# Perceiver layer: cross-attention over 12544 keys, second attention, expert network

A Trainium2 kernel in raw Bass, and a series of changes to it. Each change is traced through the code, then its result is given.

The kernel streams 12544 keys in 49 steps of 256; for each step PE projects keys and values into `k_bank` and `v_bank`, ACT and DVE split or copy them out, and DMAs place the keys in the ring `kT`. PE also multiplies each step's keys by the queries in numbered units, which `early_max` and `step_max` reduce to per-step maxima, and `block_max` joins these into one maximum per block of 4 or 5 steps. Five steps later (`LAG`) `scores` writes score banks, `exponential` reads them on ACT, and `weighted_values` sums the weighted values of a block in `pv_bank`. At the end `turn_part` transposes the twelve block sums into three reused banks, where DVE merges them with weights from the block maxima. Each engine runs its own program in order, and counting semaphores such as `mx_done`, `mx_read`, `sc_done`, `exp_ready` and `pv_done` order every hand-over of a bank.

## The inputs

The reference program's inputs, by name, type and shape:

~~~text
x: float32 [1, 128, 256]
ctx_1024: float32 [1, 12544, 256]
L0_xattn_Wq: float32 [256, 256]
L0_xattn_bq: float32 [256]
L0_xattn_Wk: float32 [256, 256]
L0_xattn_bk: float32 [256]
L0_xattn_Wv: float32 [256, 256]
L0_xattn_bv: float32 [256]
L0_xattn_Wo: float32 [256, 256]
L0_xattn_bo: float32 [256]
L0_attn_wg_w: float32 [256, 256]
L0_attn_wg_b: float32 [256]
L0_attn_wq_w: float32 [256, 256]
L0_attn_wq_b: float32 [256]
L0_attn_wk_w: float32 [256, 256]
L0_attn_wk_b: float32 [256]
L0_attn_wv_w: float32 [256, 256]
L0_attn_wv_b: float32 [256]
L0_attn_out_w: float32 [256, 256]
L0_attn_out_b: float32 [256]
L0_ffn_attn_norm_w: float32 [256]
L0_ffn_ffn_norm_w: float32 [256]
L0_ffn_wq: float32 [256, 256]
L0_ffn_wk: float32 [256, 256]
L0_ffn_wv: float32 [256, 256]
L0_ffn_wo: float32 [256, 256]
L0_ffn_router_w: float32 [256, 8]
L0_ffn_w1: float32 [8, 256, 512]
L0_ffn_w3: float32 [8, 256, 512]
L0_ffn_w2: float32 [8, 512, 256]
L0_ffn_freqs_cis: float32 [512, 16]
~~~

## The kernel

This version passes the check below. Parts that the changes do not touch are left out, as marked.

~~~python
from contextlib import ExitStack
import concourse.bass as bass
from concourse import mybir
F32 = mybir.dt.float32
F32R = mybir.dt.float32r
I32 = mybir.dt.int32
ALU = mybir.AluOpType
ACT = mybir.ActivationFunctionType
AX_X = mybir.AxisListType.X
P = 128
D = 256
DC = D // P
H = 16
HD = D // H
VW = HD + 1
PAIRS = H // 2
KEYS = 12544
SK = 256
NS = KEYS // SK
BS = 4
NB = NS // BS
LONGEST = NS - (NB - 1) * BS
LAG = BS + 1
LAST = NS - 1 + LAG
RING = 8
VRING = 10
CRING = 4
EARLY = 3
UNITS = 8
EARLY_UNITS = 4
GROUPS = 4
GH = H // GROUPS
PROBS = 12
EXPERTS = 8
INNER = 512
IC = INNER // P
SCALE = 0.25
MASKED = -4.0e9
EPS_LN, EPS_RMS, EPS_Z = 1e-5, 1e-6, 1e-6
WEIGHTS = ["xq", "xk", "xv", "xo", "aq", "ak", "av", "ag", "ao", "fq", "fk", "fv", "fo"]
BIASES = ["bxq", "bxv", "bxo", "baq", "bak", "bav", "bag", "bao", "anw", "fnw"]
C_ID, C_BM, C_CA, C_HM, C_LT = 0, 128, 256, 384, 392
C_N = C_LT + EXPERTS * EXPERTS
def block_of(n):
    return min(n // BS, NB - 1)
def first_step(b):
    return b * BS
def last_step(b):
    return NS - 1 if b == NB - 1 else b * BS + BS - 1
def units_ahead(n):
    early = min(n, LAG)
    return EARLY_UNITS * early + UNITS * (n - early)
def score_banks(k):
    late = k >= 8 * (NS - LAG)
    return [(k + a) % (4 if late else 3) for a in range(2)]
COUNTING = [
# ... lines 57 to 59 left out
    "kh_ready",
    "kl_ready",
    "kt_load0",
    "kt_load1",
    "v_done",
    "k_half",
    "v_half",
    "val_ready",
    "mx_done",
    "mx_read",
    "mparts_ready",
    "bmax_ready",
# ... lines 72 to 81 left out
ONCE = [
# ... lines 83 to 95 left out
LOADS = ["ld_x", "ld_const", "ld_q", "ld_k", "ld_v", "ld_ctx0", "ld_ctx1", "ld_ctx2", "ld_ctx3", "ld_small", "ld_tail",
         "ld_experts0", "ld_experts1", "ld_experts2", "ld_experts3", "experts_loaded", "stored"]
def perceiver_layer(nc, dr, out):
    ctx = ExitStack()
    with ctx:
        def sb(name, shape, dt=F32):
            return ctx.enter_context(nc.sbuf_tensor(name, shape, dt))
        S = {n: ctx.enter_context(nc.semaphore(n)) for n in COUNTING + ONCE + LOADS + ["dve_chain"]}
# ... lines 104 to 110 left out
        ones = sb("ones", [P, 1])
        bmax = sb("bmax", [P, NB, H])
        small = sb("small", [P, 512])
        merged_t = sb("merged", [P, H * VW])
        m_scale = sb("m_scale", [P, 1])
        bweight = small[:, 2 * HD:2 * HD + NB * H].rearrange("p (b h) -> p b h", h=H)
        xn = sb("xn", [P, D])
        xnT = sb("xnT", [P, DC, P])
# ... lines 119 to 122 left out
        ARENA = 187 * 1024 - 128
# ... lines 124 to 130 left out
                size *= n
            h = nc.alloc_sbuf_tensor_at(name, shape, dt, offset=at[0])
            at[0] += (size + 31) // 32 * 32
            assert at[0] <= arena_end, (name, at[0] - arena_end)
            return h
        kT = place("kT", [P, RING, PAIRS, SK], F32R)
        val = place("val", [P, VRING, 2, H, VW])
        qmat = [place(f"qmat{i}", [P, PAIRS, P], F32R) for i in range(2)]
        qM = place("qM", [P, PAIRS, P], F32R)
        probs_start = at[0]
        probs = [place(f"probs{i}", [P, GH, P]) for i in range(PROBS)]
        tail_start = at[0]
        ctxT = [place(f"ctxT{i}", [P, DC, SK]) for i in range(CRING)]
        cparts = [place(f"cparts{i}", [P, 2, DC, SK], F32R) for i in range(2)]
        wk = place("wk", [P, 2, DC, D], F32R)
        wv = place("wv", [P, 2, DC, D], F32R)
        temps_start = at[0]
        kst = [place(f"kst{i}", [P, 2, 2 * SK], F32R) for i in range(2)]
        parts = place("parts", [P, NB, GROUPS * P])
        parts_start = temps_start + 2 * 4096
        at[0] = parts_start
        w = {n: place("w_" + n, [P, DC, D]) for n in ("xk", "xv", "xq")}
        qparts = place("qparts", [P, PAIRS, 2, 4, HD], F32R)
        qnat = place("qnat", [P, D])
        warm = place("warm", [P, P])
        at[0] = tail_start
        for n in WEIGHTS[3:]:
            w[n] = place("w_" + n, [P, DC, D])
        assert at[0] <= temps_start
        at[0] = arena_start
        weights_start = at[0]
        w13 = [place(n, [P, EXPERTS, DC, INNER]) for n in ("w1", "w3")]
        low13 = [nc.alloc_sbuf_tensor_at(n, [P, EXPERTS, DC, INNER], F32R, offset=weights_start + i * EXPERTS * DC * INNER * 4)
                 for i, n in enumerate(("low1", "low3"))]
        w2 = place("w2", [P, EXPERTS, IC, D])
        assert at[0] <= probs_start
        high13 = nc.alloc_sbuf_tensor_at("high13", [P, 2, 2, DC, INNER], F32R, offset=probs_start)
        at[0] = probs_start + 2 * 2 * DC * INNER * 4
        pT = place("pT", [P, H, P])
        assert at[0] <= tail_start
        at[0] = temps_start
        ta = place("ta", [P, 2 * D])
        tb = place("tb", [P, 2 * D])
        tc = place("tc", [P, 2 * D])
        sm = place("sm", [P, H, P])
        kbd = place("kbd", [P, DC, H // DC, P])
        oT = place("oT", [P, GROUPS, P])
        vaug = place("vaug", [P, H, VW])
        kvr = place("kvr", [P, DC, P + H // DC])
        x1, x2, xl, hres = (place(n, [P, D]) for n in ("x1", "x2", "xl", "hres"))
        fin = place("fin", [P, D])
        share = place("share", [P, EXPERTS, 1])
        tparts = place("tparts", [P, 2, DC, P], F32R)
        B = [ctx.enter_context(nc.psum_tensor(f"bank{i}", [P, 512], F32)) for i in range(2)]
        mx = ctx.enter_context(nc.psum_tensor("maxima", [P, 1024], F32))
        mx_bank = [mx[:, 0:512], mx[:, 512:1024]]
        sc = ctx.enter_context(nc.psum_tensor("scores", [P, 1536], F32))
        B = B + mx_bank + [sc[:, 512 * i:512 * (i + 1)] for i in range(3)]
        B = B + [ctx.enter_context(nc.psum_tensor("weighted", [P, 512], F32))]
        k_bank, v_bank, sc_bank, pv_bank = B[0], B[1], B[4:7], B[7]
        late_bank = sc_bank + [B[0]]
        turn_bank = [B[2], B[3], B[1]]
        ident = const[:, C_ID:C_ID + P]
        def bv(first, n=1):
            i = BIASES.index(first)
            return bias[:, i:i + n, :]
        def per_head(v, n):
            return v.unsqueeze(2).broadcast_to([v.shape[0], v.shape[1], n])
        def over_heads(v, n):
            return v.unsqueeze(1).broadcast_to([v.shape[0], n, v.shape[1]])
        block = ctx.enter_context(nc.Block())
        @block.sync
        def _(sp):
            def weight(name):
                return w[name][:, :, :], dr["w_" + name].rearrange("(c p) n -> p c n", p=P)
            def ctx_load(n):
                if n >= CRING:
                    sp.wait_ge(S["cl_ready"], n - CRING + 1)
                sp.dma_start(ctxT[n % CRING][:, :, :], dr["ctxT"][n]).then_inc(S[f"ld_ctx{n % CRING}"], 16)
            def keys_place(n):
                sp.wait_ge(S["kl_ready"], n + 1)
                sp.wait_ge(S["pool_kt"], min(n + 1, RING))
                if n >= RING:
                    sp.wait_ge(S["sc_done"], 8 * (n - RING) + 8)
                for a in range(2 if n else 1):
                    for seg, part in enumerate((0, 1, 0)):
                        row = 64 * a + HD * seg
                        sp.dma_start(kT[row:row + HD, n % RING, :, :].bitcast(F32).rearrange("d (i t) k -> d i (t k)", t=2),
                                     kst[n % 2][64 * a:64 * a + 64, part, :].bitcast(F32)
                                     ).then_inc(S[f"kt_load{n % 2}"], 16)
            def max_rows(b):
                sp.wait_ge(S["mt_read"], b + 1)
                sp.wait_ge(S["pool_qmat"], min(b, 1) + 1)
                if b >= 2:
                    sp.wait_ge(S["sc_done"], 8 * last_step(b - 2) + 8)
                for a in range(2):
                    row = 64 * a + 3 * HD
                    sp.dma_start(qmat[b % 2][row:row + 2, :, :].bitcast(F32),
                                 maxT[2 * PAIRS * a:2 * PAIRS * (a + 1), :].bitcast(F32)
                                 ).then_inc(S["max_rows"], 16)
            sp.dma_start(x[:, :], dr["x"]).then_inc(S["ld_x"], 16)
            sp.dma_start(*weight("xk")).then_inc(S["ld_k"], 16)
            ctx_load(0)
            sp.dma_start(const[:, 0:P], dr["const"][:, 0:P]).then_inc(S["ld_const"], 16)
            sp.dma_start(kbias[:, :], dr["kbias"]).then_inc(S["ld_k"], 16)
            sp.dma_start(*weight("xq")).then_inc(S["ld_q"], 16)
            early = 2 * D
            biases = bias[:, :, :].rearrange("p n d -> p (n d)")
            sp.dma_start(biases[:, 0:early], dr["biases"][0:early].partition_broadcast(P)).then_inc(S["ld_q"], 16)
            ctx_load(1)
            sp.dma_start(*weight("xv")).then_inc(S["ld_v"], 16)
            for n in range(2, CRING):
                ctx_load(n)
            for t in range(-2, NS + 1):
                if CRING <= t + 6 < NS:
                    ctx_load(t + 6)
                for b in range(NB):
                    if t == last_step(b) + 1:
                        max_rows(b)
                if t + 2 < NS:
                    keys_place(t + 2)
                if t == LAG:
                    sp.dma_start(biases[:, early:], dr["biases"][early:].partition_broadcast(P)).then_inc(S["ld_small"], 16)
# ... lines 254 to 279 left out
            def context_low(n):
                pool.wait_ge(S["ch_ready"], n + 1)
                pool.tensor_tensor(cparts[n % 2][:, 1, :, :], ctxT[n % CRING][:, :, :],
                                   cparts[n % 2][:, 0, :, :].bitcast(F32), ALU.subtract
                                   ).then_inc(S["cl_ready"], 1)
            def key_ones(r):
                pool.memset(kT[:, r, :, :].bitcast(F32), 1.0).then_inc(S["pool_kt"], 1)
            def queries(b):
                if b == 0:
                    pool.wait_ge(S["dve_q0"], 1)
                    pool.wait_ge(S["act_q0"], 1)
                pool.tensor_copy(qmat[b][:, :, :], qM[:, :, :]).then_inc(S["pool_qmat"], 1)
# ... lines 292 to 313 left out
        def _(act):
            def context_high(n):
                act.wait_ge(S[f"ld_ctx{n % CRING}"], 16 * (n // CRING) + 16)
                if n >= 2:
                    act.wait_ge(S["v_done"], n - 1)
                act.activation(cparts[n % 2][:, 0, :, :], ctxT[n % CRING][:, :, :], ACT.Copy
                               ).then_inc(S["ch_ready"], 1)
# ... lines 321 to 328 left out
            def values_out(n):
                act.wait_ge(S["v_done"], n + 1)
                if n >= VRING:
                    act.wait_ge(S["pv_done"], 2 * (n - VRING) + 2)
                act.activation(val[:, n % VRING, :, :, 0:HD].rearrange("p j h d -> p (j h) d"),
                               v_bank[:, :].rearrange("p (g d) -> p g d", d=HD), ACT.Copy).then_inc(S["val_ready"], 1)
            def first_keys_half():
                act.wait_ge(S["kl_ready"], 1)
                act.wait_ge(S["pool_kt"], 1)
                for seg, part in enumerate((0, 1, 0)):
                    row = 64 + HD * seg
                    act.dma_start(kT[row:row + HD, 0, :, :].bitcast(F32).rearrange("d (i t) k -> d i (t k)", t=2),
                                  kst[0][64:128, part, :].bitcast(F32)).then_inc(S["kt_load0"], 16)
            def exponential(n, q):
                k = 8 * n + q
                act.wait_ge(S["sc_done"], k + 1)
                if k >= PROBS:
                    act.wait_ge(S["pv_done"], (k - PROBS) // GROUPS + 1)
                act.activation(probs[k % PROBS][:, :, :], (late_bank if n >= NS - LAG else sc_bank)[score_banks(k - q % 2)[q % 2]][:, :].rearrange("p (h q) -> p h q", q=P),
                               ACT.Exp).then_inc(S["exp_ready"], 1)
            def max_turned(b):
                act.wait_ge(S["mt_done"], b + 1)
                if b >= 1:
                    act.wait_ge(S["max_rows"], 32 * b)
                act.activation(maxT[:, :], v_bank[0:32, 0:P], ACT.Copy).then_inc(S["mt_read"], 1)
            def part_out(b):
                act.wait_ge(S["pv_done"], 2 * last_step(b) + 2)
                act.activation(parts[:, b, :], pv_bank[:, :], ACT.Copy).then_inc(S["part_ready"], 1)
# ... lines 357 to 375 left out
            for t in range(LAST + 2):
                n = t - LAG
                if t == NS:
                    act.wait_ge(S["dve_dmax"], 1)
                    act.activation(bweight[:, :, :], bweight[:, :, :], ACT.Exp).then_inc(S["act_bw"], 1)
                    part_out(NB - 2)
                if t + 2 < NS:
                    keys_high(t + 2)
                    values_out(t + 2)
                if t + 4 < NS:
                    context_high(t + 4)
                for b in range(NB - 1):
                    if t == last_step(b) + 1:
                        max_turned(b)
                for b in range(NB):
                    if n - 1 == last_step(b) and t != NS:
                        part_out(b)
# ... lines 393 to 412 left out
            def highs(e, i):
                for which in range(2):
                    for c in range(DC):
                        last = act.activation(high13[:, i, which, c, :], w13[which][:, e, c, :], ACT.Copy)
                    last.then_inc(S["act_m_high"], 1)
# ... lines 418 to 423 left out
            def sigmoid(e, i):
                act.wait_ge(S["pe_m_h1"], e + 1)
                if not isinstance(e, int) or e >= 2:
                    act.wait_ge(S["dve_m_g"], e - 1)
                act.activation(sig[i], B[i][:, :], ACT.Sigmoid, scale=m_scale[:, :]).then_inc(S["act_m_sig"], 1)
            def gated_out(e, i, loaded=None):
                if loaded is not None:
                    act.wait_ge(S["experts_loaded"], loaded)
                act.wait_ge(S["pe_m_gT"], e + 1)
                if not isinstance(e, int) or e >= 2:
                    act.wait_ge(S["pe_m_down"], e - 1)
                act.activation(gT[i], B[4 + i][:, :], ACT.Copy).then_inc(S["act_m_gT"], 1)
# ... lines 436 to 453 left out
        def _(pe):
            def transpose_d(src, bank, done):
                for c in range(DC):
                    last = pe.transpose(bank[:, c * P:(c + 1) * P], src[:, c * P:(c + 1) * P], ident)
                last.then_inc(S[done], 1)
            def project(srcT, names, bank):
                for i, name in enumerate(names):
                    for c in range(DC):
                        last = pe.matmul(bank[:, i * D:(i + 1) * D], srcT[:, c, :], w[name][:, c, :],
                                         start=(c == 0), stop=(c == DC - 1))
                return last
            products = [(pw, pc, c) for pw, pc in ((0, 0), (1, 0), (0, 1)) for c in range(DC)]
            def keys(n, t, half):
                if (t, half) == (0, 0):
# ... lines 468 to 471 left out
                    if n >= 1:
                        pe.wait_ge(S["kl_ready"], n)
                for i in range(3 * half, 3 * half + 3):
                    pw, pc, c = products[i]
# ... lines 476 to 481 left out
            def values(n, j, half):
                if (j, half) == (0, 0) and n >= 1:
                    pe.wait_ge(S["val_ready"], n)
                for i in range(3 * half, 3 * half + 3):
                    pw, pc, c = products[i]
# ... lines 487 to 490 left out
            def keys_placed(n):
                pe.wait_ge(S[f"kt_load{n % 2}"], 96 * (n // 2) + 96)
            top, low = slice(0, 64), slice(64, 128)
            def keys_product(n, swapped, i):
                t, (pw, pc, c) = i // 6, products[i % 6]
                rows, cols = (top, low)[swapped], slice(t * SK, (t + 1) * SK)
                if not swapped and i == 0:
                    pe.wait_ge(S["kl_ready"], n)
                if swapped and i == 0:
                    pe.wait_ge(S["k_half"], n - EARLY + 1)
# ... lines 501 to 506 left out
            def values_product(n, swapped, i):
                j, (pw, pc, c) = i // 6, products[i % 6]
                rows, cols = (low, top)[swapped], slice(j * D, (j + 1) * D)
                if not swapped and i == 0:
                    turned = [b for b in range(NB - 1) if last_step(b) == n - 4]
                    if turned:
                        pe.wait_ge(S["mt_read"], turned[0] + 1)
                    else:
                        pe.wait_ge(S["val_ready"], n)
                if swapped and i == 0:
                    pe.wait_ge(S["v_half"], n - EARLY + 1)
# ... lines 518 to 521 left out
            def project_both(n, swapped, first, end):
                for i in range(first, end):
                    if swapped:
                        values_product(n, True, i)
                        keys_product(n, True, i)
                    else:
                        keys_product(n, False, i)
                        values_product(n, False, i)
            def max_product(n, u, i):
                a, m, unit = u % 2, u // 2, units_ahead(n) + u
                p, late = 2 * m + i, n + 3 >= NS
                if i == 0 and late and m >= 2:
                    pe.wait_ge(S["mx_read"], unit - 3)
                elif i == 0 and late and m == 1:
                    if n + 3 == NS:
                        pe.wait_ge(S[("kl_ready", "val_ready")[a]], NS)
                    else:
                        pe.wait_ge(S["mx_read"], unit - 3)
                elif i == 0 and late and n + 3 > NS:
                    pe.wait_ge(S["mx_read"], unit - 3)
                elif i == 0:
                    pe.wait_ge(S["mx_read"], unit - 1)
                rows = (top, low)[a]
                bank = (k_bank, v_bank)[a] if late and m % 2 else mx_bank[a]
                last = pe.matmul(bank[:, i * SK:(i + 1) * SK], qM[rows, p, :], kT[rows, n % RING, p, :],
                                 start=True, stop=True)
                if i == 1:
                    last.then_inc(S["mx_done"], 1)
            def early_maxima(n, m):
                unit = units_ahead(n) + m
                if m == 0 and n == 0:
                    keys_placed(0)
                if unit >= 2:
                    pe.wait_ge(S["mx_read"], unit - 1)
                for i in range(2):
                    for a, rows in enumerate((top, low)):
# ... lines 558 to 562 left out
                last.then_inc(S["mx_done"], 1)
            def maxima_both(n, m):
                if m == 0 and n + 2 >= NS:
                    keys_placed(n)
                max_product(n, 2 * m, 0)
                max_product(n, 2 * m + 1, 0)
                if m == 0 and n + 3 < NS:
                    pe.wait_ge(S["cl_ready"], n + 4)
                for b in range(NB):
                    if m == 1 and n == first_step(b) + LAG:
                        pe.wait_ge(S["max_rows"], 32 * (b + 1))
                max_product(n, 2 * m, 1)
                max_product(n, 2 * m + 1, 1)
            def fill(n):
                for _ in range(n):
                    pe.matmul(sc_bank[2][:, 0:SK], ident_r[top, :], qM[top, 0:2, :], start=True, stop=True)
            def turn_max(b):
                pe.wait_ge(S["mparts_ready"], 2 * b + 2)
                if b < NB - 1:
                    pe.wait_ge(S["val_ready"], last_step(b) + 4)
                else:
                    pe.wait_ge(S["kl_ready"], NS)
                bank = v_bank if b < NB - 1 else k_bank
                pe.transpose(bank[:, 0:P].bitcast(F32R), maxparts[:, :, :, :].rearrange("q a s p -> q (a s p)"),
                             ident_r[:, :]).then_inc(S["mt_done"], 1)
            def scores(n, s):
                b, j, half = block_of(n), s // 2, s % 2
                k = 8 * n + 2 * s
                if n == first_step(b) and s == 0 and n + LAG >= NS:
                    pe.wait_ge(S["max_rows"], 32 * (b + 1))
                if k == 0:
                    pe.wait_ge(S["mx_read"], units_ahead(LAG))
                elif n < NS - LAG or k == 8 * (NS - LAG) + 2:
                    pe.wait_ge(S["exp_ready"], k - 1)
                elif k == 8 * (NS - LAG):
                    pe.wait_ge(S["exp_ready"], k)
                else:
                    pe.wait_ge(S["exp_ready"], k - 2)
                for r in range(GH):
                    p = GH * half + r
                    for a, rows in enumerate((top, low)):
                        last = pe.matmul((late_bank if n >= NS - LAG else sc_bank)[score_banks(k)[a]][:, r * P:(r + 1) * P], kT[rows, n % RING, p, j * P:(j + 1) * P],
                                         qmat[b % 2][rows, p, :], start=True, stop=True)
                        if r == GH - 1:
                            last.then_inc(S["sc_done"], 1)
            def weighted_values(n, j):
                b, ch = block_of(n), 2 * n + j
                first, last_chunk = ch == 2 * first_step(b), ch == 2 * last_step(b) + 1
                if first and b > 0:
                    pe.wait_ge(S["part_ready"], b)
                if ch == 0:
                    pe.wait_ge(S["dve_pvzero"], 1)
                for g in range(GROUPS):
                    pe.wait_ge(S["exp_ready"], GROUPS * ch + g + 1)
                    for r in range(GH):
                        last = pe.matmul(pv_bank[32 * r:32 * r + VW, g * P:(g + 1) * P], val[:, n % VRING, j, GH * g + r, :],
                                         probs[(GROUPS * ch + g) % PROBS][:, r, :], start=(first and g == 0), stop=last_chunk,
                                         skip_group_check=True)
                last.then_inc(S["pv_done"], 1)
            def keep_busy(n):
                for _ in range(n):
                    pe.matmul(B[6][:, 0:P], ident, ident, start=True, stop=True)
            def turn_part(b):
                pe.wait_ge(S["part_ready"], b + 1)
                if b == 0:
                    pe.wait_ge(S["ld_small"], 64)
                    pe.wait_ge(S["mx_read"], units_ahead(NS) - 3)
                if b == 1:
                    pe.wait_ge(S["mx_read"], units_ahead(NS) - 2)
                if b == 2:
                    pe.wait_ge(S["mx_read"], units_ahead(NS))
                if b >= 3:
                    pe.wait_ge(S["dve_partT_read"], b - 2)
                for g in range(GROUPS):
                    last = pe.transpose(turn_bank[b % 3][:, g * P:(g + 1) * P], parts[:, b, g * P:(g + 1) * P], ident)
                last.then_inc(S["pe_partT"], 1)
            def warm_up(n):
                for _ in range(n):
                    pe.matmul(B[6][:, 0:P], warm[:, :], warm[:, :], start=True, stop=True)
            pe.wait_ge(S["dve_warm"], 1)
            warm_up(16)
            pe.wait_ge(S["ld_const"], 16)
            pe.wait_ge(S["dve_xn"], 1)
            transpose_d(xn, B[4], "pe_xnT")
            warm_up(6)
            pe.wait_ge(S["dve_wkvl"], 1)
            for t in range(2):
                for half in range(2):
                    keys(0, t, half)
            pe.wait_ge(S["dve_xnT"], 1)
            pe.wait_ge(S["ld_q"], 32)
            project(xnT, ["xq"], B[5]).then_inc(S["pe_q"], 1)
            for t in range(2):
                for half in range(2):
                    keys(1, t, half)
            pe.wait_ge(S["act_ident"], 1)
            pe.wait_ge(S["dve_qparts"], 1)
            for i in range(2):
                for p in range(PAIRS // 2):
                    last = pe.transpose(mx_bank[i][:, p * P:(p + 1) * P].bitcast(F32R),
                                        qparts[:, PAIRS // 2 * i + p, :, :, :].rearrange("q a s d -> q (a s d)"),
                                        ident_r[:, :])
                last.then_inc(S["pe_qT"], 1)
            pe.wait_ge(S["dve_wkvl"], 2)
            for n in range(2):
                for j in range(2):
                    for half in range(2):
                        values(n, j, half)
            for t in range(2):
                for half in range(2):
                    keys(2, t, half)
            pe.wait_ge(S["dve_q0"], 1)
            pe.wait_ge(S["act_q0"], 1)
            for j in range(2):
                for half in range(2):
                    values(2, j, half)
            for t in range(LAST + 2):
                n = t - LAG
                if t < LAG:
                    early_maxima(t, 0)
                    early_maxima(t, 1)
                    for b in range(NB - 1):
                        if t == last_step(b) + 1:
                            turn_max(b)
                    fill(12)
                    project_both(t + 3, False, 0, 6)
                    early_maxima(t, 2)
                    project_both(t + 3, False, 6, 12)
                    project_both(t + 3, True, 0, 4)
                    early_maxima(t, 3)
                    project_both(t + 3, True, 4, 12)
                    continue
                if t < NS:
                    maxima_both(t, 0)
                    if t + 3 > NS:
                        maxima_both(t, 1)
                    if n >= 1:
                        weighted_values(n - 1, 0)
                        weighted_values(n - 1, 1)
                    for b in range(NB - 1):
                        if t == last_step(b) + 1:
                            turn_max(b)
                    if t + 3 < NS:
                        maxima_both(t, 1)
                        scores(n, 0)
                        project_both(t + 3, False, 0, 4)
                        for i in range(2):
                            max_product(t, 4, i)
                            values_product(t + 3, False, 4 + i)
                        scores(n, 1)
                        for i in range(2):
                            keys_product(t + 3, False, 4 + i)
                            max_product(t, 5, i)
                        project_both(t + 3, False, 6, 12)
                        scores(n, 2)
                        for i in range(2):
                            max_product(t, 6, i)
                            keys_product(t + 3, True, i)
                        for i in range(2):
                            values_product(t + 3, True, i)
                            max_product(t, 7, i)
                        project_both(t + 3, True, 2, 6)
                        scores(n, 3)
                        project_both(t + 3, True, 6, 12)
                    else:
                        if t + 3 == NS:
                            maxima_both(t, 1)
                        scores(n, 0)
                        maxima_both(t, 2)
                        scores(n, 1)
                        maxima_both(t, 3)
                        scores(n, 2)
                        scores(n, 3)
                    continue
                if t == NS:
                    turn_part(0)
                    turn_part(1)
                    turn_max(NB - 1)
                    weighted_values(n - 1, 0)
                    weighted_values(n - 1, 1)
                    turn_part(2)
                    turn_part(3)
                if n < NS:
                    scores(n, 0)
                    scores(n, 1)
                if t > NS:
                    weighted_values(n - 1, 0)
                    weighted_values(n - 1, 1)
                if n < NS:
                    for b in range(4 + 2 * (t - NS), 6 + 2 * (t - NS)):
                        if b < NB - 1:
                            turn_part(b)
                    scores(n, 2)
                    scores(n, 3)
            turn_part(NB - 1)
            keep_busy(8)
            pe.wait_ge(S["dve_att"], 1)
            transpose_d(xn, B[0], "pe_attT")
            keep_busy(3)
            pe.wait_ge(S["dve_attT"], 1)
            pe.wait_ge(S["ld_tail"], 16 * (len(WEIGHTS) - 3))
            project(xnT, ["xo"], B[1]).then_inc(S["pe_xo"], 1)
            keep_busy(6)
            pe.wait_ge(S["dve_a_xn"], 1)
            transpose_d(xn, B[0], "pe_a_xnT")
            keep_busy(3)
            pe.wait_ge(S["dve_a_xnT"], 1)
            project(xnT, ["aq", "ak"], B[1]).then_inc(S["pe_a_proj"], 1)
            project(xnT, ["av", "ag"], B[2]).then_inc(S["pe_a_proj"], 1)
            keep_busy(2)
            pe.wait_ge(S["dve_a_qkv"], 1)
            transpose_d(ta, B[3], "pe_a_qT")
            pe.wait_ge(S["dve_a_vg"], 1)
            for c in range(DC):
                pe.matmul(B[4][:, c * D:c * D + P], ta[:, D + c * P:D + (c + 1) * P], tb[:, c * P:(c + 1) * P],
                          start=True, stop=True)
                last = pe.matmul(B[4][:, c * D + P:c * D + P + 1], ta[:, D + c * P:D + (c + 1) * P], ones[:, :],
                                 start=True, stop=True)
            last.then_inc(S["pe_a_kv"], 1)
            keep_busy(6)
            pe.wait_ge(S["dve_a_kvr"], 1)
            for c in range(DC):
                last = pe.matmul(B[5][:, c * D:c * D + P + H // DC], xnT[:, c, :], kvr[:, c, :], start=True, stop=True)
            last.then_inc(S["pe_a_num"], 1)
            keep_busy(7)
            pe.wait_ge(S["dve_a_out"], 1)
            transpose_d(xn, B[0], "pe_a_outT")
            keep_busy(3)
            pe.wait_ge(S["dve_a_outT"], 1)
            project(xnT, ["ao"], B[1]).then_inc(S["pe_a_o"], 1)
            keep_busy(6)
            pe.wait_ge(S["dve_c_xn"], 1)
            transpose_d(xn, B[0], "pe_c_xnT")
            keep_busy(3)
            pe.wait_ge(S["dve_c_xnT"], 1)
            project(xnT, ["fq", "fk"], B[1]).then_inc(S["pe_c_proj"], 1)
            project(xnT, ["fv"], B[2]).then_inc(S["pe_c_proj"], 1)
            keep_busy(6)
            pe.wait_ge(S["dve_c_qk"], 1)
            for i in range(2):
                for c in range(DC):
                    last = pe.transpose((B[3], B[5])[i][:, c * P:(c + 1) * P], ta[:, (1 - i) * D + c * P:(1 - i) * D + (c + 1) * P],
                                        ident)
                last.then_inc(S["pe_c_qkT"], 1)
            keep_busy(3)
            for c in range(DC):
                for u in range(2):
                    if (c, u) == (0, 0):
                        pe.wait_ge(S["act_c_qT"], 1)
                    pe.wait_ge(S["dve_c_kbd"], 2 * c + u + 1)
                    pe.matmul(B[4 + 2 * c + u][:, :], xnT[:, c, :], kbd[:, c, GH * u:GH * (u + 1), :],
                              start=True, stop=True).then_inc(S["pe_c_scores"], 1)
            for g in range(GROUPS):
                pe.wait_ge(S["act_c_exp"], g + 1)
                for h in range(GH):
                    last = pe.transpose(B[g][:, h * P:(h + 1) * P], sm[:, GH * g + h, :], ident)
# ... lines 819 to 862 left out
            def turn(e, i):
                pe.wait_ge(S["dve_m_g"], e + 1)
                if not isinstance(e, int) or e >= 2:
                    pe.wait_ge(S["act_m_gT"], e - 1)
                for k in range(IC):
                    last = pe.transpose(B[4 + i][:, k * P:(k + 1) * P], sm[:, 8 + 4 * i + k, :], ident)
                last.then_inc(S["pe_m_gT"], 1)
# ... lines 870 to 894 left out
        def _(dve):
            links = [0]
            def link(ins):
                links[0] += 1
                ins.then_inc(S["dve_chain"], 1)
                dve.wait_ge(S["dve_chain"], links[0])
            def root_guess(v, y):
                link(dve.tensor_scalar(y.bitcast(I32), v.bitcast(I32), -0.5, float(0x5F3759DF), ALU.mult, ALU.add))
            def root_steps(minus_half_v, y, tmp):
                for _ in range(3):
                    link(dve.tensor_scalar(tmp, y, y, minus_half_v, ALU.mult, ALU.mult))
                    link(dve.tensor_scalar(y, tmp, 1.5, y, ALU.add, ALU.mult))
            def moments(src):
                link(dve.bn_stats(small[:, 0:6], src))
                link(dve.bn_aggr(small[:, 6:8], small[:, 0:6]))
# ... lines 910 to 913 left out
            def variance():
                dve.tensor_scalar(ln_half, var, EPS_LN, -0.5, ALU.add, ALU.mult)
                link(dve.tensor_scalar(ln_var, var, EPS_LN, None, ALU.add))
            def layernorm(dst, src):
                moments(src)
                variance()
                root_guess(ln_var, ln_root)
                root_steps(ln_half, ln_root, ln_tmp)
                return dve.tensor_scalar(dst, src, mean, ln_root, ALU.subtract, ALU.mult)
            def turned(dst, bank, pe_signal, signal):
                dve.wait_ge(S[pe_signal], 1)
                dve.tensor_copy(dst[:, :, :], bank[:, 0:D].rearrange("p (c n) -> p c n", n=P)).then_inc(S[signal], 1)
            def keys_low(n):
                dve.wait_ge(S["kh_ready"], n + 1)
                for t in range(2):
                    cols = slice(t * SK, (t + 1) * SK)
                    last = dve.scalar_tensor_tensor(kst[n % 2][:, 1, cols], k_bank[:, cols], kbias[:, t:t + 1],
                                                    kst[n % 2][:, 0, cols].bitcast(F32), ALU.add, ALU.subtract)
                last.then_inc(S["kl_ready"], 1)
            def early_max(n, m):
                dve.wait_ge(S["mx_done"], units_ahead(n) + m + 1)
                heads = stepmax[:, n - first_step(block_of(n)), :].rearrange("q (a p) -> q a p", a=2)
                both = (mx, sc)[m % 2][:, 0:1024].rearrange("p (a i k) -> p a i k", a=2, i=2)
                dve.tensor_reduce(heads[:, :, 2 * m:2 * m + 2], both, AX_X, ALU.max).then_inc(S["mx_read"], 1)
            def step_max(n, u):
                a, m = u % 2, u // 2
                dve.wait_ge(S["mx_done"], units_ahead(n) + u + 1)
                heads = stepmax[:, n - first_step(block_of(n)), PAIRS * a:PAIRS * (a + 1)]
                bank = (k_bank, v_bank)[a] if n + 3 >= NS and m % 2 else mx_bank[a]
                dve.tensor_reduce(heads[:, 2 * m:2 * m + 2], bank[:, :].rearrange("p (i k) -> p i k", i=2),
                                  AX_X, ALU.max).then_inc(S["mx_read"], 1)
            def block_max(b):
                dve.wait_ge(S["mx_read"], units_ahead(last_step(b) + 1))
                count = last_step(b) + 1 - first_step(b)
                dve.tensor_reduce(bmax[:, b, :], stepmax[:, 0:count, :].rearrange("p s h -> p h s"), AX_X, ALU.max
# ... lines 949 to 959 left out
            def last_max_turned():
                dve.wait_ge(S["mt_done"], NB)
                dve.wait_ge(S["max_rows"], 32 * (NB - 1))
                dve.tensor_copy(maxT[:, :], k_bank[0:32, 0:P]).then_inc(S["mt_read"], 1)
            dve.memset(warm[:, :], 0.0).then_inc(S["dve_warm"], 1)
# ... lines 965 to 992 left out
            for t in range(NS + 1):
                for b in range(NB):
                    if t == last_step(b) + 1:
                        block_max(b)
# ... lines 997 to 1008 left out
            dve.wait_ge(S["ld_small"], 64)
            dve.wait_ge(S["bmax_ready"], NB)
            link(dve.tensor_reduce(small[:, 16:32], bmax[:, :, :].rearrange("p b h -> p h b"), AX_X, ALU.max))
            for a in range(2):
                heads = bweight[:, :, :].rearrange("p b (u a r) -> p b u a r", u=2, a=2)[:, :, :, a, :]
                top = small[:, 16 + PAIRS * a:16 + PAIRS * (a + 1)].rearrange("p (u r) -> p u r", u=2)
                last = dve.tensor_tensor(heads, bmax[:, :, PAIRS * a:PAIRS * (a + 1)].rearrange("p b (u r) -> p b u r", u=2),
                                         top.unsqueeze(1).broadcast_to([P, NB, 2, GH]), ALU.subtract)
            last.then_inc(S["dve_dmax"], 1)
            dve.wait_ge(S["act_bw"], 1)
            merged = merged_t[:, :].rearrange("p (h v) -> p h v", v=VW)
            piece = small[:, 224:224 + H * VW].rearrange("p (h v) -> p h v", v=VW)
            for b in range(NB):
                dve.wait_ge(S["pe_partT"], b + 1)
                bank = turn_bank[b % 3][:, :].rearrange("p (h v) -> p h v", v=P // GH)[:, :, 0:VW]
                ins = dve.tensor_tensor(merged if b == 0 else piece, bank, per_head(bweight[:, b, :], VW), ALU.mult)
                ins.then_inc(S["dve_partT_read"], 1)
# ... lines 1026 to 1115 left out
            def masked(g):
                dve.wait_ge(S["pe_c_scores"], g + 1)
                dve.tensor_tensor(sm[:, GH * g:GH * (g + 1), :], B[4 + g][:, :].rearrange("p (h k) -> p h k", k=P),
                                  over_heads(const[:, C_CA:C_CA + P], GH), ALU.add).then_inc(S["dve_c_masked"], 1)
            def row_max(g):
                dve.wait_ge(S["dve_c_masked"], g + 1)
                dve.tensor_reduce(small[:, 16 + GH * g:16 + GH * (g + 1)], sm[:, GH * g:GH * (g + 1), :], AX_X, ALU.max
                                  ).then_inc(S["dve_c_max"], 1)
            def minus_max(g):
                dve.wait_ge(S["dve_c_max"], g + 1)
                dve.tensor_scalar(small[:, 48 + GH * g:48 + GH * (g + 1)], small[:, 16 + GH * g:16 + GH * (g + 1)],
                                  -SCALE, None, ALU.mult).then_inc(S["dve_c_sub"], 1)
# ... lines 1128 to 1163 left out
            E = EXPERTS
# ... lines 1165 to 1184 left out
            def low(e, i, which):
                dve.wait_ge(S["act_m_high"], 2 * e + (which + 1))
                dve.tensor_tensor(low13[which][:, e, :, :], w13[which][:, e, :, :],
                                  high13[:, i, which, :, :].bitcast(F32), ALU.subtract
                                  ).then_inc(S["dve_m_low"], 1)
# ... lines 1190 to 1213 left out
MATRICES = {"w_xq": ("L0_xattn_Wq", True), "w_xk": ("L0_xattn_Wk", True), "w_xv": ("L0_xattn_Wv", True),
# ... lines 1215 to 1219 left out
VECTORS = {"bxq": "L0_xattn_bq", "bxv": "L0_xattn_bv", "bxo": "L0_xattn_bo",
# ... lines 1221 to 1232 left out
def key_columns(a):
    n = a.ndim - 1
    lead = tuple(range(n))
    parted = a.reshape(a.shape[:-1] + (2, 2, 2, 2, HD))
    return parted.transpose(lead + (n + 3, n + 1, n + 4, n, n + 2)).reshape(a.shape)
def query_columns(a):
    n = a.ndim - 1
    lead = tuple(range(n))
    parted = a.reshape(a.shape[:-1] + (2, 2, GH, HD))
    return parted.transpose(lead + (n, n + 2, n + 1, n + 3)).reshape(a.shape)
def kernel(**inputs):
# ... lines 1244 to 1260 left out
    dr = {n: nc.dram_tensor(f"in_{n}", a.shape, mybir.dt.from_np(a.dtype), kind="ExternalInput").ap()
          for n, a in arrays.items()}
    out = nc.dram_tensor("out", (P, D), F32, kind="ExternalOutput").ap()
# ... lines 1264 to 1267 left out
~~~

## The check

Each version is built for the chip and then run in the instruction-level simulator with its race detector on. The run must end, and the outputs must be finite and agree with the reference within bounds. A version can fail by a data race (a PSUM bank conflict among them), a semaphore race, a deadlock, NaN or inf, wrong values, a read of memory that it has not written, or a refusal by the build. The simulator fills memory that was never written with NaN and refuses most reads of bytes that still belong to an earlier tile.

## Change 1, to the kernel above

~~~diff
--- before.py
+++ after.py
@@ -726,12 +726,16 @@
                         project_both(t + 3, True, 6, 12)
                     else:
                         if t + 3 == NS:
-                            maxima_both(t, 1)
-                        scores(n, 0)
+                            pe.wait_ge(S["kl_ready"], NS)
+                            pe.wait_ge(S["val_ready"], NS)
+                        fill(4)
+                        scores(n, 1)
+                        fill(2)
                         maxima_both(t, 2)
-                        scores(n, 1)
+                        fill(2)
+                        scores(n, 2)
+                        fill(4)
                         maxima_both(t, 3)
-                        scores(n, 2)
                         scores(n, 3)
                     continue
                 if t == NS:
@@ -744,16 +748,17 @@
                     turn_part(3)
                 if n < NS:
                     scores(n, 0)
-                    scores(n, 1)
                 if t > NS:
-                    weighted_values(n - 1, 0)
                     weighted_values(n - 1, 1)
                 if n < NS:
-                    for b in range(4 + 2 * (t - NS), 6 + 2 * (t - NS)):
-                        if b < NB - 1:
-                            turn_part(b)
+                    scores(n, 1)
+                    if 4 + 2 * (t - NS) < NB - 1:
+                        turn_part(4 + 2 * (t - NS))
                     scores(n, 2)
+                    weighted_values(n, 0)
                     scores(n, 3)
+                    if 5 + 2 * (t - NS) < NB - 1:
+                        turn_part(5 + 2 * (t - NS))
             turn_part(NB - 1)
             keep_busy(8)
             pe.wait_ge(S["dve_att"], 1)
~~~

In the last projection-free steps and after, the change adds `fill` calls, swaps `maxima_both(t, 1)` for two waits, drops a `scores(n, 0)`, and reorders `scores`, `weighted_values` and `turn_part`. Two things are to be checked: whether `fill` writes `sc_bank[2]` only after `exponential` has read it, and whether `mx_done` and `sc_done` still reach every count that `step_max` and `exponential` await.

At `t = 46`, `n` is 41. The last writer of `sc_bank[2]` before the first `fill(4)` is `scores(40, 3)`: its `k` is 326, and `326 % 3` is 2. `weighted_values(40, 1)` stands ahead of that fill and waits for `exp_ready` 328, so this bank has been read. The `fill(4)` after `scores(n, 2)` is a fault: `k = 332` also lands on `sc_bank[2]`, and no wait separates the fill from the unread scores. PE stops before it.

Through `scores(40, 3)`, `sc_done` is 8 * 41 = 328. With `scores(n, 0)` gone, PE comes to `scores(41, 1)`, `k = 330`, and waits for `exp_ready` `k - 1` = 329. The values of `k` from 0 to 327 give 328 counts; the next, `exponential(41, 0)`, waits for `sc_done` 329. Only `scores` raises `sc_done`, and its next increment is behind PE's wait.

DVE stands too: `maxima_both(46, 0)` left `mx_done` at 350, `step_max(46, 2)` waits for 351, and every later unit is behind PE. The three engines deadlock.

Verdict: it deadlocks.

Result: the version deadlocked.

~~~text
DeadlockException: Deadlock detected!
simulate(): machine quiescent with 60 timeline(s) still parked — deadlock:
  core 0 I-11815: parked on SemWait { wait: SyncWait { sync_type: semaphore, id: 111, ant_name: Some("mx_done"), wait_mode: sem_ge_imm, wait_value: Some(351), wait_reg: None }, receive_overhead_ns: 7 }
  core 0 I-11817: parked on DeviceAcquire { device: Engine { engine: DVE, component: WAIT_STAGE }, role: OTHER, parts: DeviceParts { mask: 65535, mode: 0 } }
  core 0 I-11819: parked on DeviceAcquire { device: Engine { engine: DVE, component: WAIT_STAGE }, role: OTHER, parts: DeviceParts { mask: 65535, mode: 0 } }
  core 0 I-11821: parked on DeviceAcquire { device: Engine { engine: DVE, component: WAIT_STAGE }, role: OTHER, parts: DeviceParts { mask: 65535, mode: 0 } }
[cut]
~~~

## Change 2, to the kernel above

~~~diff
--- before.py
+++ after.py
@@ -189,7 +189,7 @@
         B = B + [ctx.enter_context(nc.psum_tensor("weighted", [P, 512], F32))]
         k_bank, v_bank, sc_bank, pv_bank = B[0], B[1], B[4:7], B[7]
         late_bank = sc_bank + [B[0]]
-        turn_bank = [B[2], B[3], B[1]]
+        turn_bank = [B[1], B[2], B[3]]
         ident = const[:, C_ID:C_ID + P]
         def bv(first, n=1):
             i = BIASES.index(first)
@@ -626,10 +626,8 @@
                 pe.wait_ge(S["part_ready"], b + 1)
                 if b == 0:
                     pe.wait_ge(S["ld_small"], 64)
-                    pe.wait_ge(S["mx_read"], units_ahead(NS) - 3)
+                    pe.wait_ge(S["mx_read"], units_ahead(NS) - 1)
                 if b == 1:
-                    pe.wait_ge(S["mx_read"], units_ahead(NS) - 2)
-                if b == 2:
                     pe.wait_ge(S["mx_read"], units_ahead(NS))
                 if b >= 3:
                     pe.wait_ge(S["dve_partT_read"], b - 2)
@@ -694,7 +692,7 @@
                     continue
                 if t < NS:
                     maxima_both(t, 0)
-                    if t + 3 > NS:
+                    if t + 3 >= NS:
                         maxima_both(t, 1)
                     if n >= 1:
                         weighted_values(n - 1, 0)
@@ -725,8 +723,6 @@
                         scores(n, 3)
                         project_both(t + 3, True, 6, 12)
                     else:
-                        if t + 3 == NS:
-                            maxima_both(t, 1)
                         scores(n, 0)
                         maxima_both(t, 2)
                         scores(n, 1)
~~~

The change reorders `turn_bank` to start at `B[1]`, regroups the `mx_read` waits in `turn_part`, and issues `maxima_both(t, 1)` before `weighted_values` at `t + 3 == NS`. Two things are to be checked: whether each `mx_read` count in `turn_part` covers the last `step_max` read of the bank it overwrites, and whether the earlier `maxima_both` writes `k_bank` and `v_bank` only after `keys_low` and `values_out` have read them.

`units_ahead(NS)` is 20 + 8 * 44 = 372, so step 48 holds units 364 to 371. `max_product` puts `u = 4` on `B[2]`, `u = 5` on `B[3]`, `u = 6` on `k_bank` (`B[0]`) and `u = 7` on `v_bank` (`B[1]`). `step_max` raises `mx_read` once per unit, so 371 counts the read of `u = 6`, and only 372 counts that of `u = 7`. `turn_part(0)` now writes `turn_bank[0]`, which is `B[1]`, after a wait for 371. Its other waits are on `part_ready` and `ld_small`, which do not count that read. PE may transpose into `B[1]` while DVE reduces it, a bank collision by the Trainium skill's page "PSUM — Partial Sum Buffer". `B[2]` and `B[3]` are covered by the wait for 372 at `b == 1`.

At step 46 the moved call waits for `kl_ready` 49 before `k_bank` and for `val_ready` 49 before `v_bank`. `keys_low(48)` and `values_out(48)` raise those on their reads, so that place holds. The race is on `B[1]`.

Verdict: it fails with a data race.

Result: the version failed with a data race.

~~~text
PsumBankConflict: PSUM bank conflict (core 0): PE WRITE(bank1) and the earlier DVE READ(bank1) both use PSUM bank 1, partitions 0-31, and nothing orders them: the earlier instruction is DVE instruction #526 and engine PE is only synchronized with DVE instructions through #525. Two engines may not access one 2048-byte PSUM bank within the same 32-partition quadrant at the same time, reads included and whether or not their bytes overlap (here partitions 0-127 on DVE and 0-127 on PE): the bank is one single-ported RAM per partition and the hardware does not arbitrate. On trn2 the NEFF runs to completion and NRT reports TRAINIUM_NC_ERROR_TYPE_PSUM_COLLISION (NRT_EXEC_COMPLETED_WITH_ERR, code 1004), a colliding read can return corrupted data and a colliding Activation or DVE write is mostly dropped; measured for every pairing of a PE write, an Activation read or write and a DVE read or write in one block, clean across quadrants and across banks. Order the two with a semaphore wait, or put them on different banks. (neuron-cc's scheduler fences such pairs, in a pass concourse does not run; Tile serializes the accesses to each PSUM bank.)
[cut]
~~~

## Change 3, to the kernel above

~~~diff
--- before.py
+++ after.py
@@ -694,17 +694,15 @@
                     continue
                 if t < NS:
                     maxima_both(t, 0)
-                    if t + 3 > NS:
-                        maxima_both(t, 1)
                     if n >= 1:
                         weighted_values(n - 1, 0)
                         weighted_values(n - 1, 1)
                     for b in range(NB - 1):
                         if t == last_step(b) + 1:
                             turn_max(b)
+                    maxima_both(t, 1)
+                    scores(n, 0)
                     if t + 3 < NS:
-                        maxima_both(t, 1)
-                        scores(n, 0)
                         project_both(t + 3, False, 0, 4)
                         for i in range(2):
                             max_product(t, 4, i)
~~~

The change places one `maxima_both(t, 1)` and one `scores(n, 0)` ahead of the `t + 3 < NS` test, after `weighted_values` and `turn_max`, leaving the `else` branch as printed. Two things are to be checked: whether every step with `t < NS` issues each maxima unit and each `scores` part exactly once, and whether `maxima_both(t, 1)` in the last steps finds `k_bank` and `v_bank` already read.

For `t` from 5 to 45 the two lifted calls keep the place they had, and each is issued once. At `t = 46` the `else` branch still holds `if t + 3 == NS:` with `maxima_both(t, 1)`, followed by `scores(n, 0)`. So units 350 and 351 are issued twice at step 46, and `scores(n, 0)` twice at steps 46, 47 and 48.

The first `maxima_both(46, 1)` waits for `kl_ready` 49 and `val_ready` 49, so `keys_low` and `values_out` have read both banks. It raises `mx_done` from 350 to 352. `step_max(46, 2)` waits for 351 and then reads `k_bank`. Meanwhile PE passes `scores(41, 0)` on `exp_ready` 327, and the second `max_product(46, 2, 0)` again asks only for `kl_ready` 49, long satisfied. PE's latest `mx_read` wait, in `max_product(46, 1, 0)`, is for 348, while the read of unit 350 makes 351. PE rewrites `k_bank` unordered with DVE's read.

The second `scores(41, 0)` overwrites unread scores in the same way, but it stands later in PE's queue.

Verdict: it fails with a data race.

Result: the version failed with a data race.

~~~text
PsumBankConflict: PSUM bank conflict (core 0): DVE READ(bank0) and the earlier PE WRITE(bank0) both use PSUM bank 0, partitions 0-31, and nothing orders them: the earlier instruction is PE instruction #5764 and engine DVE is only synchronized with PE instructions through #5752. Two engines may not access one 2048-byte PSUM bank within the same 32-partition quadrant at the same time, reads included and whether or not their bytes overlap (here partitions 0-127 on PE and 0-127 on DVE): the bank is one single-ported RAM per partition and the hardware does not arbitrate. On trn2 the NEFF runs to completion and NRT reports TRAINIUM_NC_ERROR_TYPE_PSUM_COLLISION (NRT_EXEC_COMPLETED_WITH_ERR, code 1004), a colliding read can return corrupted data and a colliding Activation or DVE write is mostly dropped; measured for every pairing of a PE write, an Activation read or write and a DVE read or write in one block, clean across quadrants and across banks. Order the two with a semaphore wait, or put them on different banks. (neuron-cc's scheduler fences such pairs, in a pass concourse does not run; Tile serializes the accesses to each PSUM bank.)
[cut]
~~~
